# Expert-FFN pipeline: division of the w1 fetch, the second-matmul eviction and the b2 bias among PE, ACT, DVE and Pool

A Trainium2 kernel in raw Bass, reviewed for correctness before it was run.

## The reference

~~~python
import numpy as np
import jax
import jax.numpy as jnp
def _softmax(x, axis=-1):
    return jax.nn.softmax(x, axis=axis)
def _gelu(x):
    return jax.nn.gelu(x, approximate=True)
def _silu(x):
    return jax.nn.silu(x)
def _sigmoid(x):
    return jax.nn.sigmoid(x)
def _layernorm(x, axis=-1, eps=1e-05):
    m = jnp.mean(x, axis=axis, keepdims=True)
    v = jnp.var(x, axis=axis, keepdims=True)
    return (x - m) / jnp.sqrt(v + eps)
def _scatter_add(tgt, idx, src, axis=0):
    return tgt.at[idx].add(src)
def _segment_sum(src, seg, n):
    return jax.ops.segment_sum(src, seg, n)
kernel_name = 'mk_seq_postln_d1_jaxref_r8_6c5482'
def setup_inputs(seed: int=0):
    np.random.seed(seed)
    _w = jnp.asarray
    def _L0_attn_setup():
        import jax, jax.numpy as jnp
        import numpy as np
        B, T, C, R = (8, 128, 128, 64)
        EPS = 1e-05
        key = jax.random.key(seed)
        ks = jax.random.split(key, 8)
        x = jax.random.normal(ks[0], (B, T, C), dtype=jnp.float32)
        W_attn = jax.random.normal(ks[1], (3 * C, C), dtype=jnp.float32) * 0.02
        W_proj = jax.random.normal(ks[2], (C, C), dtype=jnp.float32) * 0.02
        lora_attn_A = jax.random.normal(ks[3], (C, R), dtype=jnp.float32) * 0.02
        lora_attn_B = jax.random.normal(ks[4], (R, 3 * C), dtype=jnp.float32) * 0.02
        lora_proj_A = jax.random.normal(ks[5], (C, R), dtype=jnp.float32) * 0.02
        lora_proj_B = jax.random.normal(ks[6], (R, C), dtype=jnp.float32) * 0.02
        bn_gamma = jnp.ones((3 * C,), dtype=jnp.float32)
        bn_beta = jnp.zeros((3 * C,), dtype=jnp.float32)
        return {'x': x, 'W_attn': W_attn, 'W_proj': W_proj, 'lora_attn_A': lora_attn_A, 'lora_attn_B': lora_attn_B, 'lora_proj_A': lora_proj_A, 'lora_proj_B': lora_proj_B, 'bn_gamma': bn_gamma, 'bn_beta': bn_beta}
    _L0_attn_in = _L0_attn_setup()
    def _L0_ffn_setup():
        import jax, jax.numpy as jnp
        import numpy as np
        B, S, D, E, H, K = (4, 256, 128, 8, 512, 2)
        EPS = 1e-06
        def _ln(x, scale, bias):
            m = jnp.mean(x, axis=-1, keepdims=True)
            v = jnp.mean(jnp.square(x - m), axis=-1, keepdims=True)
            return (x - m) * jax.lax.rsqrt(v + EPS) * scale + bias
        key = jax.random.key(seed)
        ks = jax.random.split(key, 4)
        s1 = 1.0 / np.sqrt(D)
        s2 = 1.0 / np.sqrt(H)
        return {'x': jax.random.normal(ks[0], (B, S, D), jnp.float32), 'router_ln_scale': jnp.ones((D,), jnp.float32), 'router_ln_bias': jnp.zeros((D,), jnp.float32), 'router_w': jax.random.normal(ks[1], (E, D), jnp.float32) * s1, 'router_b': jnp.zeros((E,), jnp.float32), 'expert_ln_scale': jnp.ones((E, D), jnp.float32), 'expert_ln_bias': jnp.zeros((E, D), jnp.float32), 'w1': jax.random.normal(ks[2], (E, H, D), jnp.float32) * s1, 'b1': jnp.zeros((E, H), jnp.float32), 'w2': jax.random.normal(ks[3], (E, D, H), jnp.float32) * s2, 'b2': jnp.zeros((E, D), jnp.float32)}
    _L0_ffn_in = _L0_ffn_setup()
    _d = {'L0_attn_x': _L0_attn_in['x'], 'L0_attn_W_attn': _L0_attn_in['W_attn'], 'L0_attn_W_proj': _L0_attn_in['W_proj'], 'L0_attn_lora_attn_A': _L0_attn_in['lora_attn_A'], 'L0_attn_lora_attn_B': _L0_attn_in['lora_attn_B'], 'L0_attn_lora_proj_A': _L0_attn_in['lora_proj_A'], 'L0_attn_lora_proj_B': _L0_attn_in['lora_proj_B'], 'L0_attn_bn_gamma': _L0_attn_in['bn_gamma'], 'L0_attn_bn_beta': _L0_attn_in['bn_beta'], 'L0_ffn_router_ln_scale': _L0_ffn_in['router_ln_scale'], 'L0_ffn_router_ln_bias': _L0_ffn_in['router_ln_bias'], 'L0_ffn_router_w': _L0_ffn_in['router_w'], 'L0_ffn_router_b': _L0_ffn_in['router_b'], 'L0_ffn_expert_ln_scale': _L0_ffn_in['expert_ln_scale'], 'L0_ffn_expert_ln_bias': _L0_ffn_in['expert_ln_bias'], 'L0_ffn_w1': _L0_ffn_in['w1'], 'L0_ffn_b1': _L0_ffn_in['b1'], 'L0_ffn_w2': _L0_ffn_in['w2'], 'L0_ffn_b2': _L0_ffn_in['b2']}
    _x0 = _d['L0_attn_x']
    _d['L0_attn_x'] = jax.random.normal(jax.random.fold_in(jax.random.key(seed), 1), (32, 256, 128), dtype=_x0.dtype)
    del _x0
    return _d
def reference(L0_attn_x, L0_attn_W_attn, L0_attn_W_proj, L0_attn_lora_attn_A, L0_attn_lora_attn_B, L0_attn_lora_proj_A, L0_attn_lora_proj_B, L0_attn_bn_gamma, L0_attn_bn_beta, L0_ffn_router_ln_scale, L0_ffn_router_ln_bias, L0_ffn_router_w, L0_ffn_router_b, L0_ffn_expert_ln_scale, L0_ffn_expert_ln_bias, L0_ffn_w1, L0_ffn_b1, L0_ffn_w2, L0_ffn_b2):
    def _L0_attn_ref(x, W_attn, W_proj, lora_attn_A, lora_attn_B, lora_proj_A, lora_proj_B, bn_gamma, bn_beta):
        import jax, jax.numpy as jnp
        import numpy as np
        B, T, C, R = (8, 128, 128, 64)
        EPS = 1e-05
        Bb, Tt, Cc = x.shape
        Wm_attn = W_attn + (lora_attn_A @ lora_attn_B).reshape(W_attn.shape)
        xa = jnp.einsum('btc,dc->btd', x, Wm_attn)
        mean = xa.mean(axis=(0, 1))
        var = xa.var(axis=(0, 1))
        xa = (xa - mean) * jax.lax.rsqrt(var + EPS) * bn_gamma + bn_beta
        q, k, v = jnp.split(xa, 3, axis=-1)
        scale = 1.0 / jnp.sqrt(jnp.asarray(Cc, dtype=x.dtype))
        att = jnp.einsum('btc,bsc->bts', q, k) * scale
        causal = jnp.tril(jnp.ones((Tt, Tt), dtype=bool))
        att = jnp.where(causal[None, :, :], att, -jnp.inf)
        att = jax.nn.softmax(att, axis=-1)
        y = jnp.einsum('bts,bsc->btc', att, v)
        y = jnp.einsum('btc,dc->btd', y, W_proj)
        Wm_proj = W_proj + (lora_proj_A @ lora_proj_B).reshape(W_proj.shape)
        y = jnp.einsum('btc,dc->btd', y, Wm_proj)
        return y
    def _L0_ffn_ref(x, router_ln_scale, router_ln_bias, router_w, router_b, expert_ln_scale, expert_ln_bias, w1, b1, w2, b2):
        import jax, jax.numpy as jnp
        import numpy as np
        B, S, D, E, H, K = (4, 256, 128, 8, 512, 2)
        EPS = 1e-06
        def _ln(x, scale, bias):
            m = jnp.mean(x, axis=-1, keepdims=True)
            v = jnp.mean(jnp.square(x - m), axis=-1, keepdims=True)
            return (x - m) * jax.lax.rsqrt(v + EPS) * scale + bias
        orig_shape = x.shape
        xf = x.reshape(-1, D)
        T = xf.shape[0]
        logits = _ln(xf, router_ln_scale, router_ln_bias) @ router_w.T + router_b
        probs = jax.nn.softmax(logits, axis=-1)
        topw, topi = jax.lax.top_k(probs, K)
        topw = topw / jnp.sum(topw, axis=-1, keepdims=True)
        gates = jnp.zeros((T, E), xf.dtype).at[jnp.arange(T)[:, None], topi].set(topw)
        def expert(ls, lb, W1, B1, W2, B2):
            h = jax.nn.gelu(_ln(xf, ls, lb) @ W1.T + B1, approximate=False)
            return h @ W2.T + B2
        ys = jax.vmap(expert)(expert_ln_scale, expert_ln_bias, w1, b1, w2, b2)
        out = jnp.einsum('te,etd->td', gates, ys)
        return out.reshape(orig_shape)
    x = L0_attn_x
    x = _layernorm(x + _L0_attn_ref(x, L0_attn_W_attn, L0_attn_W_proj, L0_attn_lora_attn_A, L0_attn_lora_attn_B, L0_attn_lora_proj_A, L0_attn_lora_proj_B, L0_attn_bn_gamma, L0_attn_bn_beta), axis=-1)
    x = _layernorm(x + _L0_ffn_ref(x, L0_ffn_router_ln_scale, L0_ffn_router_ln_bias, L0_ffn_router_w, L0_ffn_router_b, L0_ffn_expert_ln_scale, L0_ffn_expert_ln_bias, L0_ffn_w1, L0_ffn_b1, L0_ffn_w2, L0_ffn_b2), axis=-1)
    return x
_drawn_inputs = setup_inputs
def setup_inputs(seed=0):
    import zlib
    import numpy as np
    out = dict(_drawn_inputs(seed))
    spreads = {'L0_attn_bn_gamma': (1.0, 0.6),
     'L0_attn_bn_beta': (0.0, 0.1),
     'L0_ffn_router_ln_scale': (1.0, 0.2),
     'L0_ffn_router_ln_bias': (0.0, 0.1),
     'L0_ffn_router_b': (0.0, 0.1),
     'L0_ffn_expert_ln_scale': (1.0, 0.2),
     'L0_ffn_expert_ln_bias': (0.0, 0.1),
     'L0_ffn_b1': (0.0, 0.1),
     'L0_ffn_b2': (0.0, 0.1)}
    factors = {'L0_attn_lora_attn_A': 3.675,
     'L0_attn_lora_attn_B': 2.988,
     'L0_attn_lora_proj_A': 4.241,
     'L0_attn_lora_proj_B': 4.139}
    for name, (base, spread) in spreads.items():
        noise = np.random.default_rng([zlib.crc32(name.encode()), seed]).standard_normal(out[name].shape)
        drawn = base * np.exp(spread * noise) if base else spread * noise
        out[name] = jnp.asarray(drawn.astype(out[name].dtype))
    for name, factor in factors.items():
        out[name] = (out[name] * factor).astype(out[name].dtype)
    return out
~~~

## The kernel before

This version passed the check below.

Parts that the change does not touch are left out, as marked.

~~~python
import math
from contextlib import ExitStack
import concourse.bass as bass
from concourse import mybir
F32 = mybir.dt.float32
BF16 = mybir.dt.bfloat16
F16 = mybir.dt.float16
I32 = mybir.dt.int32
U32 = mybir.dt.uint32
ALU = mybir.AluOpType
ACT = mybir.ActivationFunctionType
AXX = mybir.AxisListType.X
P = 128
MASKED = -1e30
EPS_BN = 1e-5
EPS_POST = 1e-5
EPS_FFN = 1e-6
class Progress:
    def __init__(self, eng, sem):
        self.eng, self.sem, self.base, self.n = eng, sem, 0, 0
    def did(self, ins):
        ins.then_inc(self.sem, 1)
# ... lines 23 to 25 left out
def wait(eng, sem, value):
    if isinstance(value, int) and value <= 0:
        return
    eng.wait_ge(sem, value)
def run_steps(eng, step, total, unroll, front, back, progress=None, per_loop=0):
    loops = (total - front - back) // unroll
    for k in range(front):
# ... lines 33 to 46 left out
def build(nc, x, w_attn, w_proj, la_a, la_b, lp_a, lp_b, gamma, beta, r_ls, r_lb, r_w, r_b,
          e_ls, e_lb, w1, b1, w2, b2, out):
    NB, T, C = x.shape
    E, H, _ = w1.shape
    R = la_a.shape[1]
    HC = H // P
    NTOK = NB * T
    NT = NTOK // P
    TPB = T // P
    CAP = NTOK + P
    DUMMY = E * CAP
    NB0 = 20
    NTILE0 = 2 * NB0 * TPB + E - 1
    NTILE = 2 * NT + 2 * (E - 1)
    NPART = E + 1
    assert C == P and TPB == 2
    assert NTILE % 2 == 0 and NTILE0 <= P and NTILE - NTILE0 <= P
    W = P + 4
    DATA, FIRST, TOK, MEAN, ROOT, ROOT0 = E, E + P, E + P + 1, E + P + 2, E + P + 3, E + P + 4
    XW = ROOT0 + 1
    VW = E + P
    queues = [nc.dram_tensor(f"queue{g}", [DUMMY + E * P, W], F32, kind="Internal").ap() for g in range(2)]
    N_PADS = 4 * E * P
    ybuf = nc.dram_tensor("ybuf", [2 * NTOK + N_PADS, P], F32, kind="Internal").ap()
    with ExitStack() as ctx:
        def sb(name, shape, dt=F32):
            return ctx.enter_context(nc.sbuf_tensor(name, shape, dt))
        def sem(name):
            return ctx.enter_context(nc.semaphore(name))
        bank = [ctx.enter_context(nc.psum_tensor(f"bank{i}", [P, 512], F32)) for i in range(8)]
        xT = sb("xT", [P, NTOK])
        x_all = sb("x_all", [P, NT, XW])
        w1T = sb("w1T", [P, E, H])
        w2T = sb("w2T", [P, E, HC, P])
        b2_bc = sb("b2_bc", [P, E * P])
        b2p = sb("b2p", [P, 3, E * P], BF16)
        b2_3 = sb("b2_3", [P, E, P], BF16)
        oh_all = sb("oh_all", [P, NT, 2, E])
        gates = sb("gates", [P, NT, 2])
        def carver(region):
            used = [0]
            def carve(shape):
                n, at = 1, used[0]
                for d in shape[1:]:
                    n *= d
                used[0] += n
                assert used[0] <= region.shape[1]
                names = "abcd"[:len(shape) - 1]
                return region[:, at:at + n].rearrange(f"p ({' '.join(names)}) -> p {' '.join(names)}",
# ... lines 96 to 113 left out
        N_MAT, N_PARAM = 6, 6
        s_dve, s_pool = sem("s_dve"), sem("s_pool")
        CH, RING = 4, 4
        NCH = NT // CH
# ... lines 118 to 142 left out
        MT = sb("MT", [P, P])
# ... lines 144 to 153 left out
        LATE_W = 3
        EARLY = 2 * E - LATE_W
        after_weights = carver(w_rows[:, 0:(2 * E - LATE_W) * H])
        FIRST_W = 3
        WEIGHTS_AFTER_CHUNK = {5: 0, 6: 1, 7: 2}
# ... lines 159 to 170 left out
        U = 4
# ... lines 172 to 179 left out
        ROWS = 8
        SCAT = 16 * 2 * TPB
# ... lines 182 to 221 left out
        XR, YR = 4, 16
# ... lines 223 to 230 left out
        s_ix, s_xn = sem("s_ix"), sem("s_xn")
        s_gt, s_gts, s_w1s, s_h, s_hs, s_yy, s_ys = [sem(n) for n in (
            "s_gt", "s_gts", "s_w1s", "s_h", "s_hs", "s_yy", "s_ys")]
        LAG = 7
        FIN = 18
        assert LAG + 2 * FIN + 2 <= NTILE - NTILE0 and FIN <= NB0
        yb = late([P, U, TPB, 2, P])
        st7, mv7 = sb("st7", [P, 2, TPB, 6]), sb("mv7", [P, U, TPB, 2])
        ve, r7 = sb("ve", [P, U, TPB]), sb("r7", [P, U, TPB])
        neg_half = sb("neg_half", [P, TPB])
        eps_bn = sb("eps_bn", [P, 1])
        eps_0, eps_1 = sb("eps_0", [P, 1]), sb("eps_1", [P, 1])
        sh7 = sb("sh7", [P, U, TPB])
        s_comb, s_mv, s_pw, s_sh, s_os, s_out = [sem(n) for n in ("s_comb", "s_mv", "s_pw", "s_sh", "s_os", "s_out")]
        s_scaled, s_first = sem("s_scaled"), sem("s_first")
        s_yb = [sem(f"s_yb{i}") for i in range(U)]
        s_own_dve, s_own_pool = sem("s_own_dve"), sem("s_own_pool")
        def own_wait(eng, s_own):
            eng.sem_inc(s_own, 1)
        out_v = out.rearrange("b (j p) c -> b p j c", p=P)
        y_v = ybuf[0:2 * NTOK, :].rearrange("(b t p k) c -> b p t (k c)", t=TPB, p=P, k=2)
        s_x1, s_b2 = sem("s_x1"), sem("s_b2")
        zero_col = sb("zero_col", [P, 1])
        def x_row(b, t):
            return x_all[:, b * TPB + t, DATA:DATA + P]
        def x_cols(b, t, first, end):
            return x_all[:, b * TPB + t, first:end]
        def of_batch(b):
            return slice(b * TPB, (b + 1) * TPB)
        block = ctx.enter_context(nc.Block())
        @block.sync
        def _(sp):
            def load_chunk(c, slot):
                sp.dma_start(xin[:, slot, :, 0:P], x_chunks[c]).then_inc(s_xin[slot], 16)
            def load_expert(e, slot, use):
                wait(sp, s_w[slot], use * 32)
                sp.dma_start(w1n[:, bass.ds(e, 1)].rearrange("p a k d -> p (a k) d"),
                             w1[e].rearrange("(k p) d -> p k d", p=P)).then_inc(s_w[slot], 16)
                sp.dma_start(w2n[:, bass.ds(e, 1)].rearrange("p a h -> p (a h)"), w2[e]).then_inc(s_w[slot], 16)
            for c in range(RING):
                load_chunk(c, c)
            for dst, src in ((aA[:], la_a), (pA[:], lp_a), (aB[:], la_b), (pB[:], lp_b), (wp[:], w_proj),
                             (wa[:], w_attn.rearrange("(i a) c -> i a c", a=3))):
                sp.dma_start(dst, src).then_inc(s_mat, 16)
            def load_ahead(k, j, use, known):
                if known is not None and known < RING:
                    return
# ... lines 278 to 284 left out
            run_steps(sp, load_ahead, NCH, RING, 2 * RING, 0)
            sp.dma_start(b2_bc[:], b2.rearrange("e d -> (e d)").partition_broadcast(P)).then_inc(s_go, 16)
            sp.wait_ge(s_rows, 1)
            for g, queue in enumerate(queues):
                sp.dma_start(queue[DUMMY:DUMMY + E * P, :].rearrange("(a p) c -> p a c", p=P),
                             pad_rows[:, g * E:(g + 1) * E, :]).then_inc(s_zero, 16)
            def pad(g, e):
                end = sp.value_load(ends_i[0:1, g, e:e + 1], min_val=e * CAP, max_val=e * CAP + NTOK)
                sp.dma_start(queues[g][bass.ds(end, P), :], pad_rows[:, g * E + e, :]).then_inc(s_padd[g], 16)
            def group_ready(g, n_batch):
                for q in range(ROWS):
                    sp.wait_ge(s_scat[q], SCAT * len(range(q, n_batch, ROWS)))
                sp.wait_ge(s_padd[g], 16 * E)
            def load_rows(j, slot, queue):
                wait(sp, s_gt, j - XR + 1)
                wait(sp, s_ix, j - XR + 1)
                row = sp.value_load(tab_row[0:1, bass.ds(j, 1)], min_val=0, max_val=DUMMY + (E - 1) * P)
                sp.dma_start(xg[:, slot], queue[bass.ds(row, P), :]).then_inc(s_xg[slot], 16)
            sp.wait_ge(s_pad, 1)
            sp.wait_ge(s_pad2, 1)
            for e in range(E):
                pad(0, e)
            group_ready(0, NB0)
            sp.wait_ge(s_tab, 1)
            sp.wait_ge(s_sc, NB)
            EARLY_T = 31
# ... lines 311 to 323 left out
            def results_written(n_tiles):
                for q in range(YR):
                    sp.wait_ge(s_yo[q], 16 * len(range(q, n_tiles, YR)))
            group_ready(1, NB)
            sp.wait_ge(s_tab, 2)
            STORE_LAG, stored = 6, 0
            for i in range(NTILE - NTILE0):
# ... lines 331 to 340 left out
            for n in range(FIN, NB0):
                load_y(n)
            results_written(NTILE)
            for n in range(max(FIN, NB0), NB):
                load_y(n)
                store(stored)
                stored += 1
            for n in range(stored, NB):
                store(n)
            sp.wait_ge(s_out, 16 * NB)
        @block.gpsimd
        def _(pool):
            pg = Progress(pool, s_pool)
            pg.did(pool.memset(ones[:], 1.0))
            pg.did(pool.memset(ones_b[:], 1.0))
            pg.did(pool.memset(ones_h[:], 1.0))
            pg.did(pool.memset(cv3[:], 0.0))
            pg.did(pool.memset(b2_3[:], 0.0))
            pg.did(pool.iota(base_h[:], [[0, TPB], [CAP // P, E]], base=0, channel_multiplier=0,
                             allow_small_or_imprecise_dtypes=True))
            pg.did(pool.memset(zeros[:], 0.0))
            pg.did(pool.memset(inv_c[:], 1.0 / C))
            pg.did(pool.memset(one_col[:], 1.0))
            pg.did(pool.memset(zero_col[:], 0.0))
            for s in range(RING):
                pg.did(pool.memset(xin[:, s, :, P:P + 1], 1.0))
            pg.did(pool.memset(mask_b[:], 0.0))
            pg.did(pool.iota(iota_e[:], [[1, E]], base=0, channel_multiplier=0, allow_small_or_imprecise_dtypes=True))
            pg.did(pool.iota(g_iota[:], [[1, NPART]], base=1, channel_multiplier=0,
                             allow_small_or_imprecise_dtypes=True))
            for g in range(2):
# ... lines 372 to 374 left out
                pg.did(pool.memset(base[:, g, E:NPART], float(DUMMY)))
                pg.did(pool.memset(start[:, g, 0:1], float(g * NTILE0)))
            pg.did(pool.memset(eps_bn[:], EPS_BN))
            pg.did(pool.memset(neg_half[:], -0.5))
# ... lines 379 to 388 left out
            pg.did(pool.affine_select(out=ident[:], in_=ones[:], pattern=[[-1, P]], compare_op=ALU.is_equal,
                                      fill=0.0, base=0, channel_multiplier=1))
            pg.did(pool.affine_select(out=ident_b[:], in_=ones_b[:], pattern=[[-1, P]], compare_op=ALU.is_equal,
                                      fill=0.0, base=0, channel_multiplier=1))
            pg.did(pool.affine_select(out=mask_b[:], in_=mask_b[:], pattern=[[-1, P]], compare_op=ALU.is_ge,
                                      fill=MASKED, base=0, channel_multiplier=1))
            pg.did(pool.affine_select(out=before[:], in_=ones_h[:], pattern=[[1, P]], compare_op=ALU.is_gt,
                                      fill=0.0, base=0, channel_multiplier=-1))
            pg.did(pool.affine_select(out=not_before[:], in_=ones_h[:], pattern=[[-1, P]], compare_op=ALU.is_ge,
                                      fill=0.0, base=0, channel_multiplier=1))
            pg.settle()
            pool.sem_inc(s_const, 1)
            with pool.Fori(0, NCH // RING) as i:
                for j in range(RING):
                    pool.wait_ge(s_xin[j], i * 16 + 16)
                    pool.tensor_copy(x_all[:, bass.ds(i * (RING * CH) + j * CH, CH), DATA:DATA + P],
                                     xin[:, j, :, 0:P]).then_inc(s_cp1, 1)
            pool.wait_ge(s_go, 16)
            for n in range(3):
                pg.did(pool.tensor_copy(b2p[:, n, :], b2_bc[:]))
                pg.settle()
                row = slice(32 * n, 32 * n + 1)
                pg.did(pool.tensor_copy(b2_3[row].rearrange("p e d -> p (e d)"), b2p[row, n, :]))
                pg.settle()
                if n < 2:
                    pg.did(pool.tensor_tensor(b2_bc[:], b2_bc[:], b2p[:, n, :], ALU.subtract))
                pg.settle()
            pool.sem_inc(s_b2, 1)
            pool.wait_ge(s_gram, 1)
            pool.wait_ge(s_ev, NCH)
            pg.did(pool.memset(pad_rows[:, :, 0:P], 0.0))
            pg.did(pool.memset(pad_rows[:, :, P:P + 1], -1.0))
            pg.did(pool.iota(pad_rows[:, :, P + 1:P + 2], [[P, 2 * E], [0, 1]], base=2 * NTOK, channel_multiplier=1,
                             allow_small_or_imprecise_dtypes=True))
            pg.did(pool.memset(pad_rows[:, :, P + 2:W], 0.0))
            pg.settle()
            pool.sem_inc(s_rows, 1)
            pool.wait_ge(s_zero, 32)
            pg.did(pool.iota(pad_rows[:, :, P + 1:P + 2], [[P, 2 * E], [0, 1]], base=2 * NTOK + 2 * E * P,
                             channel_multiplier=1, allow_small_or_imprecise_dtypes=True))
            pg.settle()
            pool.sem_inc(s_pad2, 1)
            def scatter(b):
                pool.wait_ge(s_pos, b + 1)
# ... lines 433 to 438 left out
            for b in range(NB0):
                scatter(b)
            def result_step(j, q, use, known):
                wait(pool, s_ys, j + 1)
                wait(pool, s_ix, j + 1)
                own_wait(pool, s_own_pool)
                pool.indirect_dma_start(
                    out=ybuf, out_offset=bass.IndirectOffsetOnAxis(yrow[:, q:q + 1], 0),
                    in_=ysb[:, q, :], in_offset=None).then_inc(s_yo[q], 16)
            def root(n):
                pool.wait_ge(s_mv, n + 1)
# ... lines 450 to 455 left out
            BETWEEN = 6
# ... lines 457 to 464 left out
            ROOT_LAG = LAG + 3
# ... lines 466 to 480 left out
        def _(pe):
# ... lines 482 to 488 left out
            def round_opens(r):
                wait(pe, s_fold_dve, r if r < 4 else r + 1)
            def fold_round(r):
                round_opens(r)
# ... lines 493 to 523 left out
            ROUND_AFTER_CHUNK = {2: 0, 4: 1, 6: 2, 7: 3}
            def transpose_weights(first, last):
                for g in range(first, last):
# ... lines 527 to 533 left out
                    done.then_inc(s_wt, 1)
            def chunk_step(k, q, use, known):
                pe.wait_ge(s_xin[q], use * 16 + 16)
                wait(pe, s_ev, k - 1)
                for t in range(CH):
# ... lines 539 to 542 left out
                if known == 0:
                    pe.wait_ge(s_b1, 16)
                    tr(bank[6][:, 0:E * HC], b1r[:], ident[0:E * HC, 0:E * HC]).then_inc(s_b1t, 1)
                if known in ROUND_AFTER_CHUNK:
                    fold_round(ROUND_AFTER_CHUNK[known])
                if known in WEIGHTS_AFTER_CHUNK:
                    transpose_weights(WEIGHTS_AFTER_CHUNK[known], WEIGHTS_AFTER_CHUNK[known] + 1)
            run_steps(pe, chunk_step, NCH, RING, 2 * RING, 0)
            gram_zero(False).then_inc(s_gram, 1)
            pe.wait_ge(s_fold_dve, 4)
            transpose_weights(FIRST_W, FIRST_W + 1)
# ... lines 554 to 580 left out
            def scores(b, s):
# ... lines 582 to 588 left out
                mm(sc[:, 2 * P:3 * P], ident_b[:], mask_b[:], start=True, stop=False)
                mm(sc[:, 2 * P:3 * P], zT[:, s, P:T], x1, start=False, stop=True).then_inc(s_sc, 1)
            def attend_step(k, q, use, known):
                has = {d: known is None or 0 <= known - d < NB for d in (-1, 1, 5)}
                if known == 0:
# ... lines 594 to 608 left out
                if has[5]:
# ... lines 610 to 615 left out
                    add(1, ones_h, m_sum[:, s, 0, :], start=False, stop=False)
                    add(1, before, m_sum[:, s, 1, :], start=False, stop=False).then_inc(s_rk, 1)
                if has[-1]:
                    scores(k + 1, (q + 1) % 2)
                if has[1]:
# ... lines 621 to 625 left out
                    mm(bank[5][:, 0:VW], prT[:, s, 0, :], v0, start=True, stop=True)
                    mm(bank[5][:, VW:2 * VW], prT[:, s, 1, :], v0, start=True, stop=False)
                    mm(bank[5][:, VW:2 * VW], prT[:, s, 2, :], v1, start=False, stop=True).then_inc(s_y, 1)
                if known == COUNT0:
                    pe.wait_ge(s_n0, 1)
                    mm(bank[6][:, 3 * P:3 * P + E], ones_h[:], n0_h[:], start=True, stop=True).then_inc(s_n0t, 1)
                if known == COUNT0 + 2:
                    spread_table(0)
            def spread_table(g):
                pe.wait_ge(s_tabp, g + 1)
                for kind in range(2):
                    mm(bank[6][0:1, kind * P:(kind + 1) * P], tab_p[:, g, kind:kind + 1], ident[:], start=True,
                       stop=True)
                mm(bank[6][:, 2 * P:3 * P], ones[:], tab_d[:, g, :], start=True, stop=True).then_inc(s_tabt, 1)
            run_steps(pe, attend_step, NB + 1, U, NB + 1, 0)
            pe.wait_ge(s_b2, 1)
            pe.wait_ge(s_vs, NB)
            pe.wait_ge(s_tab, 1)
            def ffn_step(k, q, use, known):
                if known is None or known >= 2:
                    e = pe.value_load(tab_e[0:1, bass.ds(k - 2, 1)], min_val=0, max_val=E - 1)
                if known is None or known < NTILE:
                    pe.wait_ge(s_xn, k + 1)
                    wait(pe, s_gts, k - 1)
                    tr(bank[q % 2][:, 0:P], xg[:, q % XR, 0:P], ident[:]).then_inc(s_gt, 1)
                if known is None or 0 <= known - 1 < NTILE:
                    j, s = k - 1, (q - 1) % 2
                    pe.wait_ge(s_gts, j + 1)
                    pe.wait_ge(s_w1s, j + 1)
                    wait(pe, s_hs, j - 1)
                    for h in range(HC):
                        last = mm(bank[2 + s][:, h * P:(h + 1) * P], w1c[:, (q - 1) % XR, h * P:(h + 1) * P],
                                  xgT[:, s, :], start=True, stop=True)
                    last.then_inc(s_h, 1)
                if known is None or 0 <= known - 2 < NTILE:
                    j, s = k - 2, q % 2
                    pe.wait_ge(s_hs, j + 1)
                    wait(pe, s_ys, j - 1)
                    if known == 3:
                        pe.wait_ge(s_yr, NB)
                    mm(bank[4 + s][:, 0:P], ones_b[:], b2_3[:, bass.ds(e, 1), :].rearrange("p a d -> p (a d)"),
                       start=True, stop=False)
                    for h in range(HC):
                        last = mm(bank[4 + s][:, 0:P], hs[:, s, h, :],
                                  w2T[:, bass.ds(e, 1), h, :].rearrange("p a d -> p (a d)"),
                                  start=False, stop=(h == HC - 1))
                    last.then_inc(s_yy, 1)
                if known is not None and known < 4:
                    attend_step(NB + 1 + known, (NB + 1 + known) % U, 0, NB + 1 + known)
                if known == 4:
                    pe.wait_ge(s_pos, NB)
                    rank_rest((NB - 1) % 2).then_inc(s_tot, 1)
                if known == 9:
                    spread_table(1)
                if known is not None and known + 1 == NTILE0:
                    pe.wait_ge(s_tab, 2)
            run_steps(pe, ffn_step, NTILE + 2, 2 * XR, 4 * XR, NTILE + 2 - NTILE0 + 2 * XR)
        @block.scalar
        def _(act):
            def cp(out_, in_, bias=0.0):
                return act.activation(out_, in_, ACT.Identity, bias=bias)
            act.preload_act_table_set("natural_log_exp_and_others")
            act.dma_start(b1r[:], b1.rearrange("e (k p) -> (e k) p", p=P)).then_inc(s_b1, 16)
# ... lines 689 to 697 left out
            def copy_weights(g):
                act.wait_ge(s_wt, g + 1)
                dst = w2T[:, g].rearrange("p h d -> p (h d)") if g < E else w1T[:, g - E, :]
                cp(dst, bank[weights_bank(g)][:], bias=zero_col[:]).then_inc(s_wc, 1)
            def copy_chunk(c, q, use, known):
                act.wait_ge(s_t1, c + 1)
                cp(xT[:, bass.ds(c * (CH * P), CH * P)], bank[q][:]).then_inc(s_ev, 1)
                if known in WEIGHTS_AFTER_CHUNK:
                    copy_weights(WEIGHTS_AFTER_CHUNK[known])
            run_steps(act, copy_chunk, NCH, 2, 2 * RING, 0)
            for g in range(FIRST_W, EARLY):
                copy_weights(g)
                if g == FIRST_W + 2:
                    act.wait_ge(s_bnv, 1)
                    act.activation(bn[:, 3, :], bn[:, 0, :], ACT.Ln, bias=eps_bn[:]).then_inc(s_bnl, 1)
                    act.wait_ge(s_bnl, 1)
                    act.activation(bn[:, 1, :], bn[:, 3, :], ACT.Exp, scale=-0.5).then_inc(s_bnr, 1)
            act.wait_ge(s_fold_dve, 7)
            def copy_z(b):
                act.wait_ge(s_z, b + 1)
                wait(act, s_sc, b - 1)
                cp(zT[:, b % 2, :], bank[0][:, 0:T], bias=u_z[:]).then_inc(s_zs, 1)
            def copy_v(b):
                act.wait_ge(s_v, b + 1)
                wait(act, s_y, b - U + 1)
                from_x = bank[1][:, 0:2 * (E + VW)].rearrange("p (t c) -> p t c", t=TPB)
                cp(x_all[:, of_batch(b), 0:E], from_x[:, :, 0:E])
                cp(vs[:, b % U], from_x[:, :, E:E + VW]).then_inc(s_vs, 1)
            def roots(b):
                s = b % 2
# ... lines 728 to 732 left out
                act.activation(x_all[:, of_batch(b), ROOT:ROOT0 + 1], lnv[:, s], ACT.Exp, scale=-0.5).then_inc(s_rr, 1)
            def attend_step(k, q, use, known):
                has = {d: 0 <= k - d < NB for d in (-1, 0, 1, 3, 5)}
                if k == 0:
# ... lines 737 to 741 left out
                if has[1]:
                    b, s = k - 1, (k - 1) % 2
                    act.wait_ge(s_pt, b + 1)
                    wait(act, s_y, b - 1)
                    cp(prT[:, s].rearrange("p t c -> p (t c)"), bank[4][:, 0:3 * P]).then_inc(s_pts, 1)
                if has[0]:
                    b, s = k, k % 2
                    act.wait_ge(s_mx, b + 1)
                    wait(act, s_pt, b - 1)
                    wait(act, s_yr, b - U + 1)
                    act.activation(pr[:, s, 0, :], bank[2 + s][:, 0:P], ACT.Exp, bias=nmax[:, s, 0:1],
                                   accum_out=rsum[:, b % U, 0:1])
                    act.activation(pr[:, s, 1:3, :].rearrange("p t c -> p (t c)"), bank[2 + s][:, P:3 * P], ACT.Exp,
                                   bias=nmax[:, s, 1:2], accum_out=rsum[:, b % U, 1:2]).then_inc(s_p, 1)
                if has[3]:
                    roots(k - 3)
                if has[5]:
                    act.wait_ge(s_oh, k - 4)
                    act.activation(ge[:, of_batch(k - 5)], gd[:, of_batch(k - 5)], ACT.Exp).then_inc(s_ge, 1)
                if k < LATE_W:
                    copy_weights(EARLY + k)
            run_steps(act, attend_step, NB + 1, U, NB + 1, 0)
            def ffn_step(k, q, use, known):
                if known is None or known < NTILE:
                    act.wait_ge(s_gt, k + 1)
                    wait(act, s_h, k - 1)
                    cp(xgT[:, q % 2, :], bank[q % 2][:, 0:P], bias=one_col[:]).then_inc(s_gts, 1)
                if known is None or known >= 3:
                    j, slot = k - 3, (q - 3) % YR
                    act.wait_ge(s_yy, j + 1)
                    wait(act, s_yo[slot], (use if q >= 3 else use - 1) * 16)
                    cp(ysb[:, slot, :], bank[4 + (q - 3) % 2][:, 0:P], bias=zero_col[:]).then_inc(s_ys, 1)
                if known is None or 0 <= known - 1 < NTILE:
                    j, s = k - 1, (q - 1) % 2
                    act.wait_ge(s_h, j + 1)
                    wait(act, s_yy, j - 1)
                    act.activation(hs[:, s].rearrange("p h t -> p (h t)"), bank[2 + s][:], ACT.Gelu).then_inc(s_hs, 1)
            def norm(n):
                act.wait_ge(s_sh, n + 1)
                for t in range(TPB):
                    row = x_all[:, n * TPB + t, DATA:DATA + P]
                    last = act.activation(row, row, ACT.Identity, bias=sh7[:, n % U, t:t + 1],
                                          scale=r7[:, n % U, t:t + 1])
                last.then_inc(s_os, 1)
            def scale_second(n):
                act.wait_ge(s_yb[n % U], (n // U) * 16 + 16)
                for t in range(TPB):
                    row = yb[:, n % U, t, 0, :]
                    last = act.activation(row, row, ACT.Identity, bias=zero_col[:],
                                          scale=gates[:, n * TPB + t, 1:2])
                last.then_inc(s_scaled, 1)
            NORM_LAG = LAG + 8
            ffn_step(0, 0, 0, 0)
            roots(NB - 2)
            roots(NB - 1)
            act.preload_act_table_set("gelu_and_others")
            for k in range(1, YR + 3):
                ffn_step(k, k % YR, k // YR, k)
            LOOPED = (NTILE0 - YR - 3) // YR * YR
            run_steps(act, lambda n, q, use, known: ffn_step(n + YR + 3, (q + 3) % YR, use + 1 + (q + 3) // YR, None),
                      LOOPED, YR, 0, 0)
            for k in range(YR + 3 + LOOPED, NTILE0):
                ffn_step(k, k % YR, k // YR, k)
            normed = 0
            for k in range(NTILE0, NTILE + 3):
                ffn_step(k, k % YR, k // YR, k)
                n, second = divmod(k - NTILE0 - NORM_LAG, 2)
                if n >= 0 and not second and n < FIN - 2:
                    norm(n)
                    normed = n + 1
            for n in range(FIN, NB):
                scale_second(n)
                if normed < n - 1:
                    norm(normed)
                    normed += 1
                if normed < n - 1:
                    norm(normed)
                    normed += 1
# ... lines 820 to 822 left out
        def _(v):
# ... lines 824 to 826 left out
            v.wait_ge(s_const, 1)
            def fold_expert(e, q, use):
                def of_expert(bc):
                    return bc[:, bass.ds(e * P, P)].unsqueeze(1).to_broadcast([P, HC, P])
                w = w1n[:, bass.ds(e, 1)].rearrange("p a k d -> p (a k) d")
                v.wait_ge(s_w[q], use * 32 + 32)
                op(v.tensor_tensor(w1s[:], w, of_expert(ld_bc), ALU.mult))
                op(v.tensor_tensor(w, w, of_expert(ls_bc), ALU.mult))
# ... lines 835 to 839 left out
                pg.settle()
                v.tensor_tensor(w, w, w1k[:].unsqueeze(2).to_broadcast([P, HC, P]), ALU.add).then_inc(s_w1p, 1)
            def fold_round(r):
                v.wait_ge(s_fold_pe, r + 1)
# ... lines 844 to 869 left out
            pg.settle()
            def expert_step(e, q, use, known):
                if known is not None:
                    fold_round(known)
                fold_expert(e, q, use)
            LATE_E = 2
# ... lines 876 to 932 left out
            rkb = bank[7][:, 0:TPB * E].rearrange("p (t e) -> p t e", e=E)
            def attend_step(k, q, use, known):
                has = {d: known is None or 0 <= known - d < NB for d in (0, 1, 2, 4, 5)}
                if known == COUNT0:
# ... lines 937 to 1017 left out
            N_TILES = (NTILE0, NTILE - NTILE0)
            def list_group(g):
# ... lines 1020 to 1044 left out
                pg.settle()
                v.sem_inc(s_tabp, 1)
            def take_table(g):
                here = slice(g * NTILE0, g * NTILE0 + N_TILES[g])
                v.wait_ge(s_tabt, g + 1)
                op(v.tensor_copy(tab[:, :, here], bank[6][0:1, 0:2 * P].rearrange("p (n j) -> p n j", n=2)[
                    :, :, 0:N_TILES[g]]))
                op(v.tensor_copy(tab_bc[:, here], bank[6][:, 2 * P:2 * P + N_TILES[g]]))
                pg.settle()
                v.sem_inc(s_tab, 1)
            def list_second_group():
                v.wait_ge(s_tot, 1)
                ends = bank[7][:, 0:E]
                op(v.scalar_tensor_tensor(out=tiles_i[:, 1, :], in0=ends, scalar=P - 1.0, in1=base[:, 1, 0:E],
                                          op0=ALU.add, op1=ALU.subtract))
                op(v.tensor_copy(ends_i[:, 1], bank[7][0:1, 0:E]))
                pg.settle()
                list_group(1)
            run_steps(v, attend_step, NB + 1, U, NB + 1, 0)
            AHEAD = 2
            def fetch_w1(k, q):
                e = v.value_load(tab_e[0:1, bass.ds(k, 1)], min_val=0, max_val=E - 1)
                wait(v, s_h, k - XR + 1)
                v.tensor_copy(w1c[:, q % XR, :], w1T[:, bass.ds(e, 1), :].rearrange("p a h -> p (a h)")
                              ).then_inc(s_w1s, 1)
            def normalise(k, q, use):
                v.wait_ge(s_xg[q % XR], (use * (YR // XR) + q // XR) * 16 + 16)
                row = xg[:, q % XR, 0:P]
                v.tensor_scalar(row, row, xg[:, q % XR, MEAN - DATA:MEAN - DATA + 1],
                                xg[:, q % XR, ROOT - DATA:ROOT - DATA + 1], ALU.subtract, ALU.mult).then_inc(s_xn, 1)
                wait(v, s_yo[q], use * 16)
                v.scalar_tensor_tensor(out=yrow[:, q:q + 1], in0=xg[:, q % XR, FIRST - DATA:FIRST - DATA + 1],
                                       scalar=tab_bc[:, bass.ds(k, 1)], in1=xg[:, q % XR, TOK - DATA:TOK - DATA + 1],
                                       op0=ALU.is_equal, op1=ALU.add).then_inc(s_ix, 1)
            def ffn_step(k, q, use, known):
                fetch_w1(k + AHEAD, q + AHEAD)
                normalise(k + 1, (q + 1) % YR, use + (q + 1) // YR)
            for k in range(AHEAD):
                fetch_w1(k, k)
            normalise(0, 0, 0)
            for k in range(YR):
                if k < 4:
                    attend_step(NB + 1 + k, (NB + 1 + k) % U, 0, NB + 1 + k)
                ffn_step(k, k, 0, k)
                if k == 4:
                    v.sem_inc(s_gd, 1)
                    list_second_group()
                if k == 10:
                    take_table(1)
            LOOPED = (NTILE0 - 12 - YR) // YR * YR
            run_steps(v, lambda n, q, use, known: ffn_step(n + YR, q, use + 1, None), LOOPED, YR, 0, 0)
            for k in range(YR + LOOPED, NTILE0):
                if k == NTILE0 - 12:
                    v.wait_ge(s_ge, NB - 4)
                    v.wait_ge(s_gel, 1)
                    op(v.scalar_tensor_tensor(out=gsum[:], in0=ge[:], scalar=1.0, in1=x_all[:, :, ROOT0], op0=ALU.add,
                                              op1=ALU.mult))
                    op(v.reciprocal(sd[:], x_all[:, :, ROOT0]))
                    pg.settle()
                    op(v.reciprocal(gates[:, :, 0], gsum[:]))
                    op(v.scalar_tensor_tensor(out=eps_v[:], in0=sd[:], scalar=EPS_POST, in1=sd[:], op0=ALU.mult,
                                              op1=ALU.mult))
                    pg.settle()
                    op(v.tensor_tensor(gates[:, :, 1], ge[:], gates[:, :, 0], ALU.mult))
                ffn_step(k, k % YR, k // YR, k)
            def add_rows(n, k):
                for t in range(TPB):
                    row = x_all[:, n * TPB + t, DATA:DATA + P]
                    yield v.scalar_tensor_tensor(
                        out=row, in0=yb[:, n % U, t, k, :], scalar=gates[:, n * TPB + t, 1 - k:2 - k],
# ... lines 1115 to 1157 left out
                    last.then_inc(s_first, 1)
                if n > FIN:
                    v.wait_ge(s_comb, n)
                    stats(n - 1)
                shift(n - 2)
                if n > FIN:
                    pg.settle()
                    moments(n - 1)
                    pg.settle()
                    variance(n - 1)
            for i in range(NTILE - NTILE0):
                j = NTILE0 + i
                if j + AHEAD < NTILE:
                    fetch_w1(j + AHEAD, j + AHEAD)
                if j + 1 < NTILE:
                    normalise(j + 1, (j + 1) % YR, (j + 1) // YR)
                n, second = divmod(i - LAG - 1, 2)
                if 0 <= n <= FIN:
                    combine(n, second)
            for n in range(FIN, NB + 1):
                combine_late(n)
            shift(NB - 1)
NAMES = ("x", "W_attn", "W_proj", "lora_attn_A", "lora_attn_B", "lora_proj_A", "lora_proj_B", "bn_gamma", "bn_beta")
FFN_NAMES = ("router_ln_scale", "router_ln_bias", "router_w", "router_b", "expert_ln_scale", "expert_ln_bias",
             "w1", "b1", "w2", "b2")
def kernel(**inputs):
    import numpy as np
    import concourse.bacc as bacc
    from concourse.bass_utils import run_bass_kernel_spmd
    nc = bacc.Bacc("TRN2", target_bir_lowering=False, num_devices=1)
    arrays, args = {}, []
    for name in ["L0_attn_" + n for n in NAMES] + ["L0_ffn_" + n for n in FFN_NAMES]:
        a = np.ascontiguousarray(inputs[name])
        arrays[name] = a
        args.append(nc.dram_tensor(name, a.shape, mybir.dt.from_np(a.dtype), kind="ExternalInput").ap())
    shape = inputs["L0_attn_x"].shape
    out = nc.dram_tensor("out", shape, F32, kind="ExternalOutput").ap()
# ... lines 1195 to 1198 left out
~~~

## The change

The change rebalances the expert FFN stage. The per-tile copy of the selected expert's `w1T` into the `w1c` ring moves from the vector engine to the scalar engine. The vector engine now evicts the second matmul from PSUM and adds `b2` in fp32 on the way out. That removes the bias matmul, its three-way bf16 split on Pool and the buffers and semaphore that served it.

~~~diff
--- before.py
+++ after.py
@@ -78,10 +78,8 @@
         x_all = sb("x_all", [P, NT, XW])
         w1T = sb("w1T", [P, E, H])
         w2T = sb("w2T", [P, E, HC, P])
         b2_bc = sb("b2_bc", [P, E * P])
-        b2p = sb("b2p", [P, 3, E * P], BF16)
-        b2_3 = sb("b2_3", [P, E, P], BF16)
         oh_all = sb("oh_all", [P, NT, 2, E])
         gates = sb("gates", [P, NT, 2])
         def carver(region):
             used = [0]
@@ -248,9 +246,8 @@
         def own_wait(eng, s_own):
             eng.sem_inc(s_own, 1)
         out_v = out.rearrange("b (j p) c -> b p j c", p=P)
         y_v = ybuf[0:2 * NTOK, :].rearrange("(b t p k) c -> b p t (k c)", t=TPB, p=P, k=2)
-        s_x1, s_b2 = sem("s_x1"), sem("s_b2")
         zero_col = sb("zero_col", [P, 1])
         def x_row(b, t):
             return x_all[:, b * TPB + t, DATA:DATA + P]
         def x_cols(b, t, first, end):
@@ -354,9 +351,8 @@
             pg.did(pool.memset(ones[:], 1.0))
             pg.did(pool.memset(ones_b[:], 1.0))
             pg.did(pool.memset(ones_h[:], 1.0))
             pg.did(pool.memset(cv3[:], 0.0))
-            pg.did(pool.memset(b2_3[:], 0.0))
             pg.did(pool.iota(base_h[:], [[0, TPB], [CAP // P, E]], base=0, channel_multiplier=0,
                              allow_small_or_imprecise_dtypes=True))
             pg.did(pool.memset(zeros[:], 0.0))
             pg.did(pool.memset(inv_c[:], 1.0 / C))
@@ -402,19 +398,8 @@
                 for j in range(RING):
                     pool.wait_ge(s_xin[j], i * 16 + 16)
                     pool.tensor_copy(x_all[:, bass.ds(i * (RING * CH) + j * CH, CH), DATA:DATA + P],
                                      xin[:, j, :, 0:P]).then_inc(s_cp1, 1)
-            pool.wait_ge(s_go, 16)
-            for n in range(3):
-                pg.did(pool.tensor_copy(b2p[:, n, :], b2_bc[:]))
-                pg.settle()
-                row = slice(32 * n, 32 * n + 1)
-                pg.did(pool.tensor_copy(b2_3[row].rearrange("p e d -> p (e d)"), b2p[row, n, :]))
-                pg.settle()
-                if n < 2:
-                    pg.did(pool.tensor_tensor(b2_bc[:], b2_bc[:], b2p[:, n, :], ALU.subtract))
-                pg.settle()
-            pool.sem_inc(s_b2, 1)
             pool.wait_ge(s_gram, 1)
             pool.wait_ge(s_ev, NCH)
             pg.did(pool.memset(pad_rows[:, :, 0:P], 0.0))
             pg.did(pool.memset(pad_rows[:, :, P:P + 1], -1.0))
@@ -637,9 +622,8 @@
                     mm(bank[6][0:1, kind * P:(kind + 1) * P], tab_p[:, g, kind:kind + 1], ident[:], start=True,
                        stop=True)
                 mm(bank[6][:, 2 * P:3 * P], ones[:], tab_d[:, g, :], start=True, stop=True).then_inc(s_tabt, 1)
             run_steps(pe, attend_step, NB + 1, U, NB + 1, 0)
-            pe.wait_ge(s_b2, 1)
             pe.wait_ge(s_vs, NB)
             pe.wait_ge(s_tab, 1)
             def ffn_step(k, q, use, known):
                 if known is None or known >= 2:
@@ -662,14 +646,12 @@
                     pe.wait_ge(s_hs, j + 1)
                     wait(pe, s_ys, j - 1)
                     if known == 3:
                         pe.wait_ge(s_yr, NB)
-                    mm(bank[4 + s][:, 0:P], ones_b[:], b2_3[:, bass.ds(e, 1), :].rearrange("p a d -> p (a d)"),
-                       start=True, stop=False)
                     for h in range(HC):
                         last = mm(bank[4 + s][:, 0:P], hs[:, s, h, :],
                                   w2T[:, bass.ds(e, 1), h, :].rearrange("p a d -> p (a d)"),
-                                  start=False, stop=(h == HC - 1))
+                                  start=(h == 0), stop=(h == HC - 1))
                     last.then_inc(s_yy, 1)
                 if known is not None and known < 4:
                     attend_step(NB + 1 + known, (NB + 1 + known) % U, 0, NB + 1 + known)
                 if known == 4:
@@ -760,18 +742,21 @@
                     act.activation(ge[:, of_batch(k - 5)], gd[:, of_batch(k - 5)], ACT.Exp).then_inc(s_ge, 1)
                 if k < LATE_W:
                     copy_weights(EARLY + k)
             run_steps(act, attend_step, NB + 1, U, NB + 1, 0)
+            AHEAD = 2
+            def fetch_w1(k, q):
+                e = act.value_load(tab_e[0:1, bass.ds(k, 1)], min_val=0, max_val=E - 1)
+                wait(act, s_h, k - XR + 1)
+                cp(w1c[:, q % XR, :], w1T[:, bass.ds(e, 1), :].rearrange("p a h -> p (a h)"),
+                   bias=zero_col[:]).then_inc(s_w1s, 1)
             def ffn_step(k, q, use, known):
                 if known is None or known < NTILE:
                     act.wait_ge(s_gt, k + 1)
                     wait(act, s_h, k - 1)
                     cp(xgT[:, q % 2, :], bank[q % 2][:, 0:P], bias=one_col[:]).then_inc(s_gts, 1)
-                if known is None or known >= 3:
-                    j, slot = k - 3, (q - 3) % YR
-                    act.wait_ge(s_yy, j + 1)
-                    wait(act, s_yo[slot], (use if q >= 3 else use - 1) * 16)
-                    cp(ysb[:, slot, :], bank[4 + (q - 3) % 2][:, 0:P], bias=zero_col[:]).then_inc(s_ys, 1)
+                if known is None or known + AHEAD < NTILE:
+                    fetch_w1(k + AHEAD, q + AHEAD)
                 if known is None or 0 <= known - 1 < NTILE:
                     j, s = k - 1, (q - 1) % 2
                     act.wait_ge(s_h, j + 1)
                     wait(act, s_yy, j - 1)
@@ -790,22 +775,27 @@
                     last = act.activation(row, row, ACT.Identity, bias=zero_col[:],
                                           scale=gates[:, n * TPB + t, 1:2])
                 last.then_inc(s_scaled, 1)
             NORM_LAG = LAG + 8
+            act.wait_ge(s_tab, 1)
+            for k in range(AHEAD):
+                fetch_w1(k, k)
             ffn_step(0, 0, 0, 0)
             roots(NB - 2)
             roots(NB - 1)
             act.preload_act_table_set("gelu_and_others")
-            for k in range(1, YR + 3):
-                ffn_step(k, k % YR, k // YR, k)
-            LOOPED = (NTILE0 - YR - 3) // YR * YR
-            run_steps(act, lambda n, q, use, known: ffn_step(n + YR + 3, (q + 3) % YR, use + 1 + (q + 3) // YR, None),
-                      LOOPED, YR, 0, 0)
-            for k in range(YR + 3 + LOOPED, NTILE0):
-                ffn_step(k, k % YR, k // YR, k)
+            LOOP = 2 * XR
+            for k in range(1, LOOP):
+                ffn_step(k, k % LOOP, k // LOOP, k)
+            LOOPED = (NTILE0 - AHEAD - LOOP) // LOOP * LOOP
+            run_steps(act, lambda n, q, use, known: ffn_step(n + LOOP, q, use + 1, None), LOOPED, LOOP, 0, 0)
+            for k in range(LOOP + LOOPED, NTILE0):
+                if k + AHEAD == NTILE0:
+                    act.wait_ge(s_tab, 2)
+                ffn_step(k, k % LOOP, k // LOOP, k)
             normed = 0
-            for k in range(NTILE0, NTILE + 3):
-                ffn_step(k, k % YR, k // YR, k)
+            for k in range(NTILE0, NTILE + 1):
+                ffn_step(k, k % LOOP, k // LOOP, k)
                 n, second = divmod(k - NTILE0 - NORM_LAG, 2)
                 if n >= 0 and not second and n < FIN - 2:
                     norm(n)
                     normed = n + 1
@@ -1060,14 +1050,15 @@
                 op(v.tensor_copy(ends_i[:, 1], bank[7][0:1, 0:E]))
                 pg.settle()
                 list_group(1)
             run_steps(v, attend_step, NB + 1, U, NB + 1, 0)
-            AHEAD = 2
-            def fetch_w1(k, q):
-                e = v.value_load(tab_e[0:1, bass.ds(k, 1)], min_val=0, max_val=E - 1)
-                wait(v, s_h, k - XR + 1)
-                v.tensor_copy(w1c[:, q % XR, :], w1T[:, bass.ds(e, 1), :].rearrange("p a h -> p (a h)")
-                              ).then_inc(s_w1s, 1)
+            LAST = 3
+            def evict(j, q, use):
+                e = v.value_load(tab_e[0:1, bass.ds(j, 1)], min_val=0, max_val=E - 1)
+                v.wait_ge(s_yy, j + 1)
+                wait(v, s_yo[q], use * 16)
+                v.tensor_tensor(ysb[:, q, :], bank[4 + q % 2][:, 0:P],
+                                b2_bc[:, bass.ds(e * P, P)], ALU.add).then_inc(s_ys, 1)
             def normalise(k, q, use):
                 v.wait_ge(s_xg[q % XR], (use * (YR // XR) + q // XR) * 16 + 16)
                 row = xg[:, q % XR, 0:P]
                 v.tensor_scalar(row, row, xg[:, q % XR, MEAN - DATA:MEAN - DATA + 1],
@@ -1076,13 +1067,13 @@
                 v.scalar_tensor_tensor(out=yrow[:, q:q + 1], in0=xg[:, q % XR, FIRST - DATA:FIRST - DATA + 1],
                                        scalar=tab_bc[:, bass.ds(k, 1)], in1=xg[:, q % XR, TOK - DATA:TOK - DATA + 1],
                                        op0=ALU.is_equal, op1=ALU.add).then_inc(s_ix, 1)
             def ffn_step(k, q, use, known):
-                fetch_w1(k + AHEAD, q + AHEAD)
                 normalise(k + 1, (q + 1) % YR, use + (q + 1) // YR)
-            for k in range(AHEAD):
-                fetch_w1(k, k)
+                if known is None or known >= LAST:
+                    evict(k - LAST, (q - LAST) % YR, use if q >= LAST else use - 1)
             normalise(0, 0, 0)
+            v.wait_ge(s_go, 16)
             for k in range(YR):
                 if k < 4:
                     attend_step(NB + 1 + k, (NB + 1 + k) % U, 0, NB + 1 + k)
                 ffn_step(k, k, 0, k)
@@ -1090,9 +1081,9 @@
                     v.sem_inc(s_gd, 1)
                     list_second_group()
                 if k == 10:
                     take_table(1)
-            LOOPED = (NTILE0 - 12 - YR) // YR * YR
+            LOOPED = (NTILE0 - 13 - YR) // YR * YR
             run_steps(v, lambda n, q, use, known: ffn_step(n + YR, q, use + 1, None), LOOPED, YR, 0, 0)
             for k in range(YR + LOOPED, NTILE0):
                 if k == NTILE0 - 12:
                     v.wait_ge(s_ge, NB - 4)
@@ -1166,15 +1157,16 @@
                     pg.settle()
                     variance(n - 1)
             for i in range(NTILE - NTILE0):
                 j = NTILE0 + i
-                if j + AHEAD < NTILE:
-                    fetch_w1(j + AHEAD, j + AHEAD)
                 if j + 1 < NTILE:
                     normalise(j + 1, (j + 1) % YR, (j + 1) // YR)
+                evict(j - LAST, (j - LAST) % YR, (j - LAST) // YR)
                 n, second = divmod(i - LAG - 1, 2)
                 if 0 <= n <= FIN:
                     combine(n, second)
+            for j in range(NTILE - LAST, NTILE):
+                evict(j, j % YR, j // YR)
             for n in range(FIN, NB + 1):
                 combine_late(n)
             shift(NB - 1)
 NAMES = ("x", "W_attn", "W_proj", "lora_attn_A", "lora_attn_B", "lora_proj_A", "lora_proj_B", "bn_gamma", "bn_beta")
~~~

## The check

The check is the build for the chip, then a run in the instruction-level simulator with its race detector on. The run must end, and the outputs must be finite and agree with the reference within bounds. The ways it can end:

A. it passes
B. a data race: two accesses to the same memory (SBUF, PSUM or DRAM) that nothing orders, a PSUM bank conflict among them
C. a semaphore race: a wait that different increments can meet, or an increment or clear that is not ordered with a wait and can change what the wait sees
D. deadlock or hang: instructions wait on each other for ever, whether the build finds the cycle, the simulator stops, or the run times out
E. NaN or inf turns up in an output or on the way
F. wrong values: finite, but they differ from the reference by more than the check allows
G. a read of memory that was never written or still holds another tile's data, or an access out of bounds
H. the build refuses the kernel: no space, an operand or instruction that the hardware rules do not allow, or a check of the builder such as low-precision accumulation
I. the chip stops the program with an error

## The review, before the run

**w1c ring (ACT writes, PE reads).** `fetch_w1(k + AHEAD)` waits for `s_h >= k - 1`, so tile k-2, the previous user of that slot, has been multiplied. PE still waits `s_w1s >= j + 1`. ACT makes 2 prefetches, then one per step while `known + AHEAD < NTILE`, which gives 142. `LOOP = 8` is a multiple of XR = 4 and of 2, so the slots and banks agree with PE's.

**ACT loop.** NTILE0 = 87 and NTILE = 142. LOOPED = 77 // 8 * 8 = 72, so the loop covers k = 8..79 and reads `tab_e` up to index 81. `s_tab >= 2` is awaited at k = 85, just before index 87 is read. The last step, k = 142, does only the Gelu of tile 141.

**w1T.** ACT now reads what ACT wrote in `copy_weights`. The last copy is at attend step 2. Later Exp, `s_p`, PE, `s_pt` chains return to ACT many times before the first fetch, so the same-engine read after write is ordered.

**w1c storage.** It may be carved from an older region such as xT. ACT has waited `s_mx` for batch 31, which follows the last scores, and `s_v` for batch 31.

**PSUM banks 4 and 5.** DVE reads `bank[4 + q % 2]` after `s_yy >= j + 1`. PE rewrites that bank only after `s_ys >= j - 1`, the eviction of tile j-2. `start=(h == 0)` opens the group now that the bias matmul is gone, which the Trainium skill's PSUM page requires of a group's first matmul. Only one DVE input is in PSUM. Bank 5's attention reader is still covered by `s_yr`.

**ysb and s_ys.** `evict` waits `s_yo[q] >= use * 16`, with use = j // 16 for q on both sides of LAST. The DVE loop covers k = 16..63 (48 steps under either 12 or 13). Evictions run 0..83, then 84..138, then 139..141, which makes 142. Pool's result DMA waits `s_ys >= j + 1`.

**b2.** DVE waits `s_go >= 16` before the first eviction. Nothing now modifies `b2_bc`. `bass.ds(e * P, P)` ends at 1024 at most. The fp32 add replaces an exact-style split, so the numerics hold.

**Startup cycle.** DVE step 3 runs `attend_step(36)` before `evict(0)`. PE step 3 needs no `s_ys`, and PE step 4 needs `s_ys >= 1`, which DVE step 3 gives. `list_second_group` waits for PE step 4, and `take_table(1)` for PE step 9. Both are reachable.

**Lost orderings.** Pool's `r7[n % U]` was ordered after ACT's norm(n-4) through ACT's `s_ys`. The path is now evict(97+2n), PE, then ACT step 98+2n, which still covers norm(n-3). Pool's copies out of `xin` are now followed directly by the `pad_rows` memsets. If the two share storage, this is an in-order write after read on one engine. The fold code already does this on DVE with `w`.

**Least trust: the tail, where DVE waits on Pool and Pool now waits on DVE.** With ROOT_LAG = 10, Pool's root(n) probably follows result_step(97+2n). That needs evict(97+2n), which DVE issues at i = 13+2n.
- A shift(n) in combine(n+2, 0), at i = 12+2n, would close a cycle.
- At i = 13+2n or later it is free, because `evict` precedes `combine` in the iteration.
- `combine_late(FIN)` starts at shift(16), so the loop must stop at shift(15). Together with NORM_LAG = 15 this fits a shift near i = 14+2n.

The sync queue's wait for all 87 first-group results needs evict(86) at i = 2, hence row 90. If `load_y` starts near LAG = 7, that row has been loaded.

**Build.** `value_load` and dynamic slices already occur on several engines, and SBUF use shrinks. The visible code has no remaining use of `s_x1`, `s_b2`, `b2p` or `b2_3`.

Chances: A 77%, B 7%, C 1%, D 10%, E 1%, F 2%, G 1%, H 1%, I 0%.

Forecast: A

## The result

The version failed with a data race.

~~~text
RaceCondition: Single-core race (core 0)
WRITE(xin) without proper synchronization with prior op READ(xin) which is Pool instruction #56, but this WRITE is only synchronized with Pool instructions through #55.
Prior Instruction I-2123 :  PL TensorCopy out=[dt.float32@x_all_set:R[Pool_tmp_2130][[9024, 128], [141, 4], [1, 128]]] in=[dt.float32@xin_set:[[2112, 128], [132, 4], [1, 128]]]  update:S[s_cp1]++1
Current Instruction I-2172 :  PL Memset wait:S[s_ev]>=16 out=[dt.float32@xin_set:[[2112, 128], [132, 16], [1, 128]]] mode=Const constant=0  update:S[s_pool]++1
~~~

## The repair

A later version passed the same check. Against the failing version:

~~~diff
--- before.py
+++ after.py
@@ -393,18 +393,19 @@
             pg.did(pool.affine_select(out=not_before[:], in_=ones_h[:], pattern=[[-1, P]], compare_op=ALU.is_ge,
                                       fill=0.0, base=0, channel_multiplier=1))
             pg.settle()
             pool.sem_inc(s_const, 1)
             with pool.Fori(0, NCH // RING) as i:
                 for j in range(RING):
                     pool.wait_ge(s_xin[j], i * 16 + 16)
                     pool.tensor_copy(x_all[:, bass.ds(i * (RING * CH) + j * CH, CH), DATA:DATA + P],
                                      xin[:, j, :, 0:P]).then_inc(s_cp1, 1)
+            pool.wait_ge(s_cp1, NCH)
             pool.wait_ge(s_gram, 1)
             pool.wait_ge(s_ev, NCH)
             pg.did(pool.memset(pad_rows[:, :, 0:P], 0.0))
             pg.did(pool.memset(pad_rows[:, :, P:P + 1], -1.0))
             pg.did(pool.iota(pad_rows[:, :, P + 1:P + 2], [[P, 2 * E], [0, 1]], base=2 * NTOK, channel_multiplier=1,
                              allow_small_or_imprecise_dtypes=True))
             pg.did(pool.memset(pad_rows[:, :, P + 2:W], 0.0))
             pg.settle()
             pool.sem_inc(s_rows, 1)
~~~

## Why

**The shared storage.** The two instructions in the message are two lines of Pool's code.
- The READ is `pool.tensor_copy(x_all[...], xin[:, j, :, 0:P]).then_inc(s_cp1, 1)` in the `Fori` loop. Its input is 4 rows (CH) of 128 values at pitch 132, and its output pitch is 141, which is XW = 8 + 128 + 4 + 1.
- The WRITE is `pg.did(pool.memset(pad_rows[:, :, 0:P], 0.0))`: 16 rows (2 * E) of 128 at pitch 132 (W), constant 0, increment on `s_pool`.

The tool places that write in `xin_set`, whose row is 2112 = 16 * 132 elements. So `pad_rows` lies over the storage of `xin`.

**What ordered them before.** Between the loop and the memset, the earlier version ran the bf16 split of `b2`. Its Pool instructions were counted through `pg.did` and followed by `pg.settle()`. Those settles came after instructions that themselves came after the sixteen copies. Pool therefore had waited for its own later work before it reached the memset, and the copies were covered as a side effect. That version passed.

**What the change removed.** With the split went every settle between the loop and the memset. The remaining waits are these:
- `pool.wait_ge(s_xin[j], i * 16 + 16)` waits for a load. It says nothing about the Pool copy that follows it.
- `pool.wait_ge(s_gram, 1)` waits for PE.
- `pool.wait_ge(s_ev, NCH)` waits for ACT's evacuation of PE's transposes.

PE and ACT follow a separate path from the loaded `xin`, and the printed lines of that path show no wait for the last copies. Pool's copies increment `s_cp1`, and Pool did not wait on it. The memset carries `s_ev >= 16`, and the tool finds the memset synchronized only with Pool instructions up to #55. The copy is #56, so the write over its source is unordered.

A plausible source of the cover up to #55 is the load ring. If a refill of a slot waits on `s_cp1`, the loads of the last four chunks imply that the first twelve copies are done. The run does not say which loop trip #56 belongs to, so this stays a reading.

**The repair.** One line was added: `pool.wait_ge(s_cp1, NCH)`, just after the loop. Each copy increments `s_cp1` once. The loop makes NCH // RING = 4 trips of 4 copies, which is 16 = NCH. The wait passes only when all sixteen copies have completed, so the memset cannot overtake any of them.

This is a cure by a real completion wait. It names the copies directly instead of relying on an unrelated settle. The repaired version passed, and the diff contains no other line. It follows that the rest of the rebalancing needed no repair for this check: ACT's `fetch_w1`, DVE's `evict`, the new loop lengths and `start=(h == 0)`.

**What is not settled.** A `pg.settle()` placed after one further counted Pool instruction would probably also do (not run). Whether any of the deleted settles alone would have been enough was not run either.

## On a chip

Harm on a chip looks unlikely but is not excluded by anything shown. The Trainium skill's GPSIMD Engine Reference warns that consecutive Pool instructions do not synchronise the eight cores, but its stale-read case concerns partitions that a different core wrote; here both instructions span the same 128 partitions, and each core starts the next instruction after its own share. That page gives no measurement of a write after a read, so this rests on inference from it and from the code.

## The review in hindsight

The review found the exact place and closed it wrongly: "If the two share storage, this is an in-order write after read on one engine. The fold code already does this on DVE with `w`." It assumed that issue order on one engine is enough, and carried a precedent from DVE over to Pool without checking it. B was left at 7% and the forecast was A.

Two things in the code spoke against closing it. A memset to a constant needs no data, yet it sits behind `pool.wait_ge(s_gram, 1)` and `pool.wait_ge(s_ev, NCH)`. Waits on the chunk pipeline make sense there if `pad_rows` reuses the chunks' storage, so the "if" deserved to be treated as likely, although the declaration of `pad_rows` is not among the printed lines.

Next, the copies signal `s_cp1` and not `s_pool`, and after the deletion Pool had no wait on either between the loop and the memset. A weaker hint stood in the deleted block: it put `pg.settle()` between the copy that reads `b2_bc` and the subtract that writes it, though the later reads of `b2p` called for a settle there as well.

The condition should have gone into "Least trust" beside the tail. The tail did not fail: the repaired version passed with it unchanged.

## What to carry to other kernels

When a change deletes a block of work, list every wait and settle inside it and ask what else those waits ordered, not only what the deleted work needed. For each buffer overwritten soon after that point, find a wait or an explicit drain that covers the completion of its last reader on each engine, the same engine's own reads included. A wait on another engine's completion over the same data does not by itself cover a reader that runs on a parallel path. Make the wait name the reader's own semaphore, counted over all trips, so that the ordering does not hang on unrelated work that a later change may delete.
